# A change to a kernel

A Trainium2 kernel in Tile. Each change is traced through the code before it is run; then its result is given, and at the end why.

## The inputs

The reference program's inputs, by name, type and shape:

~~~text
L0_attn_x: float32 [2, 2048, 256]
L0_attn_Wq: float32 [3, 256, 256]
L0_attn_bq: float32 [3, 256]
L0_attn_Wk: float32 [3, 256, 256]
L0_attn_bk: float32 [3, 256]
L0_attn_Wv: float32 [3, 256, 256]
L0_attn_bv: float32 [3, 256]
L0_attn_Wo: float32 [3, 256, 256]
L0_attn_bo: float32 [3, 256]
L0_attn_omega: float32 [3, 16, 8]
L0_attn_ln1_g: float32 [3, 256]
L0_attn_ln1_b: float32 [3, 256]
L0_attn_ln2_g: float32 [3, 256]
L0_attn_ln2_b: float32 [3, 256]
L0_attn_W1: float32 [3, 256, 1024]
L0_attn_bf1: float32 [3, 1024]
L0_attn_W2: float32 [3, 1024, 256]
L0_attn_bf2: float32 [3, 256]
L0_ffn_wqkv: float32 [2, 256, 1536]
L0_ffn_q_scale: float32 [2, 64]
L0_ffn_k_scale: float32 [2, 64]
L0_ffn_wo: float32 [2, 512, 256]
L0_ffn_ln_g: float32 [2, 256]
L0_ffn_ln_b: float32 [2, 256]
L0_ffn_w1: float32 [2, 256, 1364]
L0_ffn_b1: float32 [2, 1364]
L0_ffn_w2: float32 [2, 682, 256]
L0_ffn_b2: float32 [2, 256]
L0_c: float32 [2, 256]
L0_wmod: float32 [256, 1536]
~~~

## The kernel

This version passes the check below. Parts that the changes do not touch are left out, as marked.

~~~python
from contextlib import ExitStack
import concourse.bass as bass
import concourse.tile as tile
from concourse import mybir
from concourse._compat import with_exitstack
F32 = mybir.dt.float32
AF = mybir.ActivationFunctionType
ALU = mybir.AluOpType
AX = mybir.AxisListType
PSUM = bass.MemoryType.PSUM
P = 128
KT = 2
TB = 512
NCH = TB // P
TA = 256
NCA = TA // P
EPS = 1e-5
C_ID, C_CAUS, C_MEAN, C_NH, C_HM, C_HM2, C_WIN, C_END = 0, 128, 256, 384, 512, 520, 536, 792
V_C = 0
V_A = 4
VA = {"bq": 0, "bk": 2, "bo": 4, "g1": 6, "b1": 8, "g2": 10, "b2": 12, "bf1": 14, "bf2": 22}
VA_N = 24
V_F = V_A + 3 * VA_N
VF = {"lg": 0, "lb": 2, "b1a": 4, "b1g": 10, "b2": 16}
VF_N = 18
V_END = V_F + 2 * VF_N
HID_CH = [114] * 5 + [112]
@with_exitstack
def block_kernel(ctx: ExitStack, tc: tile.TileContext, t: dict, out: bass.AP):
    nc = tc.nc
    x_in = t["x"]
    B, S, D = x_in.shape
    NB = S // TB
    LA = t["Wq"].shape[0]
    DFF = t["W1"].shape[2]
    NF = DFF // P
    LF = t["wqkv"].shape[0]
    INNER = t["wo"].shape[1]
    HID = t["w2"].shape[1]
    NH = 8
    HD = 17
    const = ctx.enter_context(tc.tile_pool(name="const", bufs=1))
    xres = ctx.enter_context(tc.tile_pool(name="xres", bufs=B * NB))
    cst = const.tile([P, C_END], F32, name="cst")
    nc.sync.dma_start(cst, t["consts"])
    vec = const.tile([P, V_END], F32, name="vec")
    nc.sync.dma_start(vec, t["vecs"])
    ident = cst[:, C_ID : C_ID + P]
    caus = cst[:, C_CAUS : C_CAUS + P]
    mean_w = cst[:, C_MEAN : C_MEAN + P]
    nhalf = cst[:, C_NH : C_NH + P]
    hmask = cst[:, C_HM : C_HM + 8]
    hm2 = cst[:, C_HM2 : C_HM2 + 16]
    win = cst[:, C_WIN : C_WIN + 256]
    eps_t = const.tile([P, 1], F32, name="eps_t")
    nc.gpsimd.memset(eps_t, EPS)
    mhalf = const.tile([P, 16], F32, name="mhalf")
    nc.gpsimd.memset(mhalf, -0.5)
    mod = const.tile([P, 6, KT, B], F32, name="mod")
    omt = const.tile([P, LA, 8, 2, 8], F32, name="omt")
    bvb = const.tile([P, LA, D], F32, name="bvb")
    nc.gpsimd.dma_start(bvb, t["bv"].partition_broadcast(P))
    nc.scalar.preload_act_table_set("natural_log_exp_and_others")
    def in_turns(ahead, a, b):
        for _ in range(ahead):
            next(a, None)
        live = [a, b]
        while live:
            live = [g for g in live if next(g, live) is not live]
    def pipelined(chains, lag):
        chains, live = iter(chains), []
        while True:
# ... lines 73 to 78 left out
            for e in list(live):
                e[1] += 1
                if next(e[0], live) is live:
                    live.remove(e)
    def layer_norm(src, dst, gain, bias, psum_tile, work, rpool):
        n = src.shape[2]
        def mean_of(v, name):
            m = psum_tile(name)[:, :n]
            for kt in range(KT):
                nc.tensor.matmul(m, mean_w, v[:, kt, :], start=(kt == 0), stop=(kt == KT - 1))
            return m
        mean = mean_of(src, "mean")
        d = work.tile([P, KT, n], F32, tag="w4", name="ln_d")
        nc.vector.tensor_tensor(d, src, mean.unsqueeze(1).to_broadcast([P, KT, n]), ALU.subtract)
        sq = work.tile([P, KT, n], F32, tag="w4", name="ln_sq")
        nc.scalar.activation(sq, d, AF.Square)
        yield
        var = mean_of(sq, "var")
        rs = rpool.tile([P, n], F32, tag="rs", name="ln_rs")
        nc.scalar.activation(rs, var, AF.Ln, bias=eps_t)
        nc.scalar.activation(rs, rs, AF.Exp, scale=-0.5)
        nc.vector.tensor_tensor(d, d, rs.unsqueeze(1).to_broadcast([P, KT, n]), ALU.mult)
        for kt in range(KT):
            nc.vector.tensor_scalar(dst[kt], d[:, kt, :], gain(kt), bias(kt), ALU.mult, ALU.add)
    xT = {}
    with ExitStack() as c1:
        wp = c1.enter_context(tc.tile_pool(name="wA", bufs=1))
        psum = c1.enter_context(tc.tile_pool(name="psA", bufs=1, space=PSUM))
        def mm_tile(name):
            return psum.tile([P, TB], F32, tag="mm", name=name, bufs=2)
        def sm_tile(name):
            return psum.tile([P, 16 * HD], F32, tag="sm", name=name, bufs=2)
        with tc.tile_pool(name="pro", bufs=1) as pro:
            wmod = pro.tile([P, KT, 6 * D], F32, name="wmod")
            nc.scalar.dma_start(wmod, t["wmod"].rearrange("(k p) n -> p k n", p=P))
            om_rep = pro.tile([P, LA, 8], F32, name="om_rep")
            for h in range(8):
                nc.gpsimd.dma_start(om_rep[16 * h : 16 * h + 16], t["omega"].rearrange("l d m -> d l m"))
            W = {}
            for l in range(LA):
                for n, (name, kts, width) in enumerate(
                    (("Wq", KT, D), ("Wk", KT, D), ("Wv", KT, D), ("Wo", KT, D), ("W1", KT, DFF), ("W2", NF, D))
                ):
                    w = wp.tile([P, kts, width], F32, name=f"{name}{l}")
                    (nc.sync if n % 2 else nc.scalar).dma_start(
                        w, t[name][l].rearrange("(k p) n -> p k n", p=P)
                    )
                    W[name, l] = w
            cv = vec[:, V_C : V_C + KT * B]
            sg = pro.tile([P, KT * B], F32, name="sg")
            nc.scalar.activation(sg, cv, AF.Exp, scale=-1.0)
            nc.vector.tensor_scalar(sg, sg, 1.0, None, ALU.add)
            nc.vector.reciprocal(sg, sg)
            nc.vector.tensor_tensor(sg, sg, cv, ALU.mult)
            pm = mm_tile("pm")
            for m in range(6 * KT):
# ... lines 135 to 145 left out
            for i in (2, 5):
                sgn = pro.tile([P, KT, B], F32, name=f"sgn{i}")
                nc.vector.tensor_scalar(sgn, mod[:, i], 0.0, 2.0, ALU.is_ge, ALU.mult)
                nc.vector.tensor_scalar(sgn, sgn, -1.0, None, ALU.add)
                neg = pro.tile([P, KT, B], F32, name=f"neg{i}")
                nc.vector.tensor_scalar(neg, mod[:, i], -1.0, None, ALU.mult)
                nc.vector.tensor_tensor(neg, neg, mod[:, i], ALU.max)
                nc.vector.tensor_scalar(neg, neg, 0.25, None, ALU.max)
                nc.vector.tensor_tensor(mod[:, i], sgn, neg, ALU.mult)
            for l in range(LA):
                nc.vector.tensor_tensor(
                    omt[:, l].rearrange("p h s m -> p (h s) m"),
                    om_rep[:, l, :].unsqueeze(1).to_broadcast([P, 16, 8]),
                    hm2.unsqueeze(2).to_broadcast([P, 16, 8]),
                    ALU.mult,
                )
        hp = c1.enter_context(tc.tile_pool(name="hA", bufs=4))
        work = c1.enter_context(tc.tile_pool(name="workA", bufs=5))
        rp = c1.enter_context(tc.tile_pool(name="rA", bufs=2))
        fp = c1.enter_context(tc.tile_pool(name="featA", bufs=2))
        sp = c1.enter_context(tc.tile_pool(name="smallA", bufs=2))
        def load_block(b, n):
            xin = work.tile([P, NCA, D], F32, tag="w4", name="xin")
            nc.sync.dma_start(
                xin, x_in[b, n * TA : (n + 1) * TA, :].rearrange("(c p) d -> p c d", p=P)
            )
            at = n * TA % TB
            if at == 0:
                xT[b, n * TA // TB] = xres.tile([P, KT, TB], F32, tag="x", name=f"x_{b}_{n}")
            xt = xT[b, n * TA // TB][:, :, at : at + TA]
            tp = mm_tile("xtp").rearrange("p (k c) -> p k c", k=KT)
            for kt in range(KT):
                for c in range(NCA):
                    nc.tensor.transpose(
                        tp[:, kt, c * P : (c + 1) * P], xin[:, c, kt * P : (kt + 1) * P], ident
                    )
            nc.scalar.copy(xt, tp)
            return xt
        state = {}
        def favor_layer(b, n, l, h):
            va = V_A + l * VA_N
            def v(name, i=0):
                return vec[:, va + VA[name] + i : va + VA[name] + i + 1]
            om = omt[:, l].rearrange("p h s m -> p (h s m)")
            xs, xq = {}, {}
            for wn, bn in (("Wq", "bq"), ("Wk", "bk")):
                pq = mm_tile("pq").rearrange("p (g c) -> p g c", g=KT)
                for g in range(KT):
                    for kt in range(KT):
                        nc.tensor.matmul(
                            pq[:, g, :],
                            W[wn, l][:, kt, g * P : (g + 1) * P],
# ... lines 198 to 201 left out
                xs[wn] = fp.tile([P, KT, TA], F32, tag=f"xs{wn}", name="xs")
                for g in range(KT):
                    nc.vector.tensor_scalar(xs[wn][:, g, :], pq[:, g, :], v(bn, g), 0.5, ALU.add, ALU.mult)
                xq[wn] = fp.tile([P, KT, TA], F32, tag=f"xq{wn}", name="xq")
                nc.scalar.activation(xq[wn], xs[wn], AF.Square)
            yield
            feat = []
            for wn in ("Wq", "Wk"):
                pu = mm_tile("pu").rearrange("p (g c) -> p g c", g=KT)
                for g in range(KT):
                    nc.tensor.matmul(pu[:, g, :], om, xs[wn][:, g, :], start=True, stop=False)
                    nc.tensor.matmul(pu[:, g, :], nhalf, xq[wn][:, g, :], start=False, stop=True)
                ft = fp.tile([P, KT, TA], F32, tag=f"f{wn}", name="ft")
                nc.scalar.activation(ft, pu, AF.Exp)
                feat.append(ft)
            qf, kf = feat
            pk = mm_tile("pk").rearrange("p (c g f) -> p c g f", c=NCA, g=KT)
            for c in range(NCA):
                for g in range(KT):
                    cs = slice(c * P, (c + 1) * P)
                    nc.tensor.matmul(pk[:, c, g, :], xs["Wk"][:, g, cs], om, start=True, stop=False)
                    nc.tensor.matmul(pk[:, c, g, :], xq["Wk"][:, g, cs], nhalf, start=False, stop=True)
            ktm = fp.tile([P, NCA, KT, P], F32, tag="ktm", name="ktm")
            nc.scalar.activation(ktm, pk, AF.Exp)
            yield
            aT = fp.tile([P, KT, TA], F32, tag="aT", name="aT", bufs=1)
            for c in range(NCA):
                cs = slice(c * P, (c + 1) * P)
                pv = sm_tile("pv")
                for kt in range(KT):
                    nc.tensor.matmul(
                        pv[:, :D], h[:, kt, cs], W["Wv", l][:, kt, :], start=(kt == 0), stop=(kt == KT - 1)
                    )
                va_t = sp.tile([P, 16, HD], F32, tag="vaug", name="vaug", bufs=3)
                nc.gpsimd.memset(va_t[:, :, 16:17], 1.0)
                nc.vector.tensor_tensor(
                    va_t[:, :, :16],
                    pv[:, :D].rearrange("p (h d) -> p h d", h=16),
                    bvb[:, l, :].rearrange("p (h d) -> p h d", h=16),
                    ALU.add,
                )
                vflat = va_t.rearrange("p h d -> p (h d)")
                att = []
                for g in range(KT):
                    qe = sp.tile([P, 8, P], F32, tag="qe", name="qe")
                    nc.gpsimd.tensor_tensor(
                        qe,
                        qf[:, g, cs].unsqueeze(1).to_broadcast([P, 8, P]),
                        hmask.unsqueeze(2).to_broadcast([P, 8, P]),
                        ALU.mult,
                    )
                    for hh in range(2):
                        sc = psum.tile([P, 4, P], F32, tag="sc", name="sc", bufs=2)
                        nc.tensor.matmul(
                            sc, kf[:, g, cs], qe[:, 4 * hh : 4 * hh + 4, :], start=True, stop=True
                        )
                        am = sp.tile([P, 4, P], F32, tag="att", name="att", bufs=5)
                        nc.vector.tensor_tensor(
                            am, sc, caus.unsqueeze(1).to_broadcast([P, 4, P]), ALU.mult
                        )
                        att.append(am)
                    yield
                st = state.get((b, l))
                nd = sm_tile("nd").rearrange("p (h d) -> p h d", h=16)
                for g in range(KT):
                    if st is not None:
                        nc.tensor.matmul(
                            nd[:, 8 * g : 8 * g + 8, :].rearrange("p h d -> p (h d)"),
                            qf[:, g, cs],
                            st[:, g * 8 * HD : (g + 1) * 8 * HD],
                            start=True,
                            stop=False,
                        )
                    for j in range(8):
                        hd = 8 * g + j
                        nc.tensor.matmul(
                            nd[:, hd, :],
                            att[hd // 4][:, hd % 4, :],
                            va_t[:, hd, :],
                            start=st is None,
                            stop=(st is None or j == 7),
                        )
                if (n + 1) * TA < S or c < NCA - 1:
                    su = sm_tile("su")
                    for g in range(KT):
                        gs = slice(g * 8 * HD, (g + 1) * 8 * HD)
                        nc.tensor.matmul(su[:, gs], ktm[:, c, g, :], vflat[:, gs], start=True, stop=True)
                    new = sp.tile([P, 16 * HD], F32, tag=f"st{b}{l}", name="st")
                    nc.vector.tensor_tensor(
                        new.rearrange("p (g h d) -> p g h d", g=KT, h=8),
                        su.rearrange("p (g h d) -> p g h d", g=KT, h=8),
                        hmask.unsqueeze(1).unsqueeze(3).to_broadcast([P, KT, 8, HD]),
                        ALU.mult,
                    )
                    if st is not None:
                        nc.vector.tensor_tensor(new, new, st, ALU.add)
                    state[b, l] = new
                rd = sp.tile([P, 16], F32, tag="rd", name="rd")
                nc.vector.tensor_scalar(rd.unsqueeze(2), nd[:, :, 16:17], 16e-6, None, ALU.add)
                nc.vector.reciprocal(rd, rd)
                a = sp.tile([P, D], F32, tag="a", name="a")
                nc.vector.tensor_tensor(
                    a.rearrange("p (h d) -> p h d", h=16),
                    nd[:, :, :16],
                    rd.unsqueeze(2).to_broadcast([P, 16, 16]),
                    ALU.mult,
                )
                yield
                pt = sm_tile("pt")
                for kt in range(KT):
                    nc.tensor.transpose(pt[:, kt * P : (kt + 1) * P], a[:, kt * P : (kt + 1) * P], ident)
                nc.scalar.copy(aT[:, :, cs], pt[:, : KT * P].rearrange("p (k c) -> p k c", k=KT))
            yield
            s = work.tile([P, KT, TA], F32, tag="w4", name="s1")
            po = mm_tile("po").rearrange("p (m c) -> p m c", m=KT)
            for m in range(KT):
                for kt in range(KT):
                    nc.tensor.matmul(
                        po[:, m, :],
                        W["Wo", l][:, kt, m * P : (m + 1) * P],
                        aT[:, kt, :],
                        start=(kt == 0),
                        stop=(kt == KT - 1),
                    )
            for m in range(KT):
                nc.vector.scalar_tensor_tensor(
                    s[:, m, :], po[:, m, :], v("bo", m), h[:, m, :], ALU.add, ALU.add
                )
            yield
            h1 = hp.tile([P, KT, TA], F32, tag="h1", name="h1", bufs=3)
            yield from layer_norm(
                s, [h1[:, 0, :], h1[:, 1, :]], lambda k: v("g1", k), lambda k: v("b1", k), mm_tile, work, rp
            )
            yield
            acc = [psum.tile([P, TA], F32, tag="acc", name=f"acc{m}", bufs=2) for m in range(KT)]
            fr = {}
            for f in range(NF + 1):
                if f < NF:
                    pf = psum.tile([P, TA], F32, tag="sc", name="pf", bufs=2)
                    for kt in range(KT):
                        nc.tensor.matmul(
                            pf,
                            W["W1", l][:, kt, f * P : (f + 1) * P],
                            h1[:, kt, :],
                            start=(kt == 0),
                            stop=(kt == KT - 1),
                        )
                    fr[f] = fp.tile([P, TA], F32, tag="fr", name="fr", bufs=3)
                    nc.scalar.activation(fr[f], pf, AF.Relu, bias=v("bf1", f))
                if f > 0:
                    for m in range(KT):
                        nc.tensor.matmul(
                            acc[m],
                            W["W2", l][:, f - 1, m * P : (m + 1) * P],
                            fr[f - 1],
                            start=(f == 1),
                            stop=(f == NF),
                        )
                if f % 2:
                    yield
            s = work.tile([P, KT, TA], F32, tag="w4", name="s2")
            for m in range(KT):
                nc.vector.scalar_tensor_tensor(
                    s[:, m, :], acc[m], v("bf2", m), h1[:, m, :], ALU.add, ALU.add
                )
            yield
            h2 = hp.tile([P, KT, TA], F32, tag="h", name="h2")
            yield from layer_norm(
                s, [h2[:, 0, :], h2[:, 1, :]], lambda k: v("g2", k), lambda k: v("b2", k), mm_tile, work, rp
            )
            return h2
        def favor_stack(b):
            for n in range(S // TA):
                xt = load_block(b, n)
                yield
                h = hp.tile([P, KT, TA], F32, tag="h", name="h0")
                yield from layer_norm(
                    xt,
                    [h[:, 0, :], h[:, 1, :]],
                    lambda k: mod[:, 1, k, b : b + 1],
                    lambda k: mod[:, 0, k, b : b + 1],
                    mm_tile,
                    work,
                    rp,
                )
                yield
                for l in range(LA):
                    h = yield from favor_layer(b, n, l, h)
                    yield
                for kt in range(KT):
                    nc.vector.scalar_tensor_tensor(
                        xt[:, kt, :], h[:, kt, :], mod[:, 2, kt, b : b + 1], xt[:, kt, :], ALU.mult, ALU.add
                    )
        in_turns(9, favor_stack(0), favor_stack(1))
    with ExitStack() as c2:
        strm = c2.enter_context(tc.tile_pool(name="strm", bufs=B * NB + 1))
        hnp = c2.enter_context(tc.tile_pool(name="hn", bufs=2))
        wp = c2.enter_context(tc.tile_pool(name="wF", bufs=1))
        work = c2.enter_context(tc.tile_pool(name="workF", bufs=8))
        rp = c2.enter_context(tc.tile_pool(name="rF", bufs=2))
        ap_ = c2.enter_context(tc.tile_pool(name="attF", bufs=2))
        psum = c2.enter_context(tc.tile_pool(name="psF", bufs=1, space=PSUM))
        def mm2(name):
            return psum.tile([P, TB], F32, tag="mm", name=name, bufs=3)
        def new_stream(b, n, before):
            s = strm.tile([P, 2 * TB + 1], F32, tag="s", name=f"s_{b}_{n}")
            if before is None:
                nc.gpsimd.memset(s[:, TB : TB + 1], 0.0)
            else:
                nc.gpsimd.tensor_copy(s[:, TB : TB + 1], before[:, 2 * TB : 2 * TB + 1])
            return s
        def rows(s):
            return [s[:, :TB], s[:, TB + 1 :]]
        cur = {}
        def enter(b, n):
            s = new_stream(b, n, cur.get((b, n - 1)))
            cur[b, n] = s
            yield from layer_norm(
                xT[b, n],
                rows(s),
                lambda k: mod[:, 4, k, b : b + 1],
                lambda k: mod[:, 3, k, b : b + 1],
                mm2,
                work,
                rp,
            )
        pipelined([enter(b, n) for n in range(NB) for b in range(B)], 1)
        for l in range(LF):
            vf = V_F + l * VF_N
            def v(name, i=0, rows_=P, vf=vf):
                return vec[:rows_, vf + VF[name] + i : vf + VF[name] + i + 1]
            wqkv = wp.tile([P, KT, 3 * INNER], F32, tag="wqkv", name="wqkv")
            nc.sync.dma_start(wqkv, t["wqkv"][l].rearrange("(k p) n -> p k n", p=P))
            wo = wp.tile([P, INNER // P, D], F32, tag="wo", name="wo")
            nc.scalar.dma_start(wo, t["wo"][l].rearrange("(k p) n -> p k n", p=P))
            rc = wp.tile([P, S // P, 2, 64], F32, tag="rc", name="rc")
            nc.sync.dma_start(rc, t["rope_c"])
            rsn = wp.tile([P, S // P, 2, 64], F32, tag="rsn", name="rsn")
            nc.scalar.dma_start(rsn, t["rope_s"])
            qks = wp.tile([P, 2, 64], F32, tag="qks", name="qks")
            nc.gpsimd.dma_start(qks[:, 0, :], t["q_scale"][l].partition_broadcast(P))
            nc.gpsimd.dma_start(qks[:, 1, :], t["k_scale"][l].partition_broadcast(P))
            w1 = wp.tile([P, KT, 2 * HID], F32, tag="w1", name="w1")
            nc.sync.dma_start(w1, t["w1"][l].rearrange("(k p) n -> p k n", p=P))
            w2 = wp.tile([HID_CH[0], len(HID_CH), D], F32, tag="w2", name="w2")
# ... lines 447 to 463 left out
            def attn_tile(b, n, c):
                s = cur[b, n]
                ti = n * NCH + c
                qk = work.tile([P, 2, NH, 64], F32, tag="w4", name="qk")
                vt = ap_.tile([P, INNER], F32, tag="v", name="vt", bufs=3)
# ... lines 469 to 482 left out
                sq = work.tile([P, 2 * NH, 64], F32, tag="w4", name="sq")
                nc.scalar.activation(sq, qk.rearrange("p i h d -> p (i h) d"), AF.Square)
                ss = ap_.tile([P, 2 * NH], F32, tag="ss", name="ss")
# ... lines 486 to 488 left out
                rot = work.tile([P, 2, NH, 64], F32, tag="w4", name="rot")
# ... lines 490 to 504 left out
                qT = ap_.tile([P, NH // 2, P], F32, tag="qT", name="qT")
                kT = ap_.tile([P, NH // 2, P], F32, tag="kT", name="kT", bufs=3)
                for i, dst in ((0, qT), (1, kT)):
                    tp = psum.tile([P, TB], F32, tag="tr", name="tp", bufs=2)
# ... lines 509 to 524 left out
                mx = ap_.tile([P, NH], F32, tag="mx", name="mx")
                sm = ap_.tile([P, NH], F32, tag="sum", name="sum")
                av = psum.tile([P, NH, 64], F32, tag="av", name="av", bufs=1)
                probs = []
                for hg in range(2):
                    pm = work.tile([P, 4, nj * P], F32, tag="w4", name="pm")
                    probs.append(pm)
                    sp_ = psum.tile([P, 2, TB], F32, tag="sim", name="sim", bufs=1)
# ... lines 533 to 569 left out
                for hg in range(2):
                    pm = probs[hg]
                    for h2 in range(2):
                        hd0 = 4 * hg + 2 * h2
                        tp = psum.tile([P, TB], F32, tag="tr", name="ptp", bufs=2)
# ... lines 575 to 580 left out
                        pT = ap_.tile([P, TB], F32, tag="pT", name="pT", bufs=3)
# ... lines 582 to 599 left out
                ot = ap_.tile([P, INNER], F32, tag="ot", name="ot")
# ... lines 601 to 607 left out
                tp = psum.tile([P, TB], F32, tag="tr", name="otp", bufs=2)
                for k in range(INNER // P):
                    nc.tensor.transpose(tp[:, k * P : (k + 1) * P], ot[:, k * P : (k + 1) * P], ident)
                oT = ap_.tile([P, TB], F32, tag="oT", name="oT")
# ... lines 612 to 631 left out
            def mlp_block(b, n):
                y = mid[b, n]
                hb = hnp.tile([P, KT, TB], F32, tag="hn", name="hn")
# ... lines 635 to 644 left out
                acc = psum.tile([P, KT, TB], F32, tag="sim", name="acc", bufs=1)
                ge = {}
                for f in range(len(HID_CH) + 1):
                    if f < len(HID_CH):
                        w, o = HID_CH[f], f * HID_CH[0]
                        pg = psum.tile([P, TB], F32, tag="tr", name="pg", bufs=2)
# ... lines 651 to 660 left out
                        ge[f] = ap_.tile([HID_CH[0], TB], F32, tag="pT", name="ge", bufs=3)
# ... lines 662 to 665 left out
                    if f > 0:
                        w = HID_CH[f - 1]
                        for m in range(KT):
                            nc.tensor.matmul(
                                acc[:, m, :],
                                w2[:w, f - 1, m * P : (m + 1) * P],
                                ge[f - 1][:w, :],
                                start=(f == 1),
                                stop=(f == len(HID_CH)),
                            )
                    yield
                last = l == LF - 1
                if not last:
                    z = new_stream(b, n, nxt.get((b, n - 1)))
                    zr = rows(z)
                else:
                    z = work.tile([P, KT, TB], F32, tag="w4", name="z")
                    zr = [z[:, 0, :], z[:, 1, :]]
                for m in range(KT):
                    nc.vector.scalar_tensor_tensor(
                        zr[m], acc[:, m, :], v("b2", m), rows(y)[m], ALU.add, ALU.add
                    )
                nxt[b, n] = z
                if last:
                    for m in range(KT):
                        nc.vector.scalar_tensor_tensor(
                            zr[m], zr[m], mod[:, 5, m, b : b + 1], xT[b, n][:, m, :], ALU.mult, ALU.add
                        )
                    res = work.tile([P, NCH, D], F32, tag="w4", name="res")
                    for c2_ in range(NCH // 2):
                        tp = psum.tile([P, 2, D], F32, tag="tr", name="ztp", bufs=2)
                        for u in range(2):
                            c = 2 * c2_ + u
                            for m in range(KT):
                                nc.tensor.transpose(
                                    tp[:, u, m * P : (m + 1) * P], zr[m][:, c * P : (c + 1) * P], ident
                                )
                        nc.scalar.copy(res[:, 2 * c2_ : 2 * c2_ + 2, :], tp)
                    nc.sync.dma_start(
                        out[b, n * TB : (n + 1) * TB, :].rearrange("(c p) d -> p c d", p=P), res
                    )
            pipelined([mlp_block(b, n) for b in range(B) for n in range(NB)], 6)
            cur = nxt
_PLAIN = {
    "x": "L0_attn_x",
    "Wq": "L0_attn_Wq",
    "Wk": "L0_attn_Wk",
    "Wv": "L0_attn_Wv",
    "Wo": "L0_attn_Wo",
    "W1": "L0_attn_W1",
# ... lines 716 to 725 left out
}
def _consts():
    import numpy as np
    c = np.zeros((P, C_END), np.float32)
# ... lines 730 to 739 left out
    return c
def _rope(S, dh=64, window=128):
    import numpy as np
    f = np.float32
# ... lines 744 to 757 left out
    return out
def _vecs(inp):
    import numpy as np
    v = np.zeros((P, V_END), np.float32)
    def put(col, a, width=P):
        for k in range(0, len(a), width):
            part = a[k : k + width]
            v[: len(part), col + k // width] = part
    c = inp["L0_c"]
    for kt in range(KT):
# ... lines 768 to 786 left out
def kernel(**inputs):
# ... lines 788 to 796 left out
    args = {
        k: nc.dram_tensor(f"in_{k}_dram", a.shape, mybir.dt.from_np(a.dtype), kind="ExternalInput").ap()
# ... lines 799 to 801 left out
    out = nc.dram_tensor("out_0_dram", shape, F32, kind="ExternalOutput").ap()
# ... lines 803 to 807 left out
~~~

## The check

Each version is built for the chip and then run in the instruction-level simulator with its race detector on. The run must end, and the outputs must be finite and agree with the reference within bounds. A version can fail by a data race, a semaphore race, a deadlock, NaN or inf, wrong values, a read of memory that it has not written, or a refusal by the build. The simulator fills memory that was never written with NaN and refuses most reads of bytes that still belong to an earlier tile. Tile gives a tile its slot at its first write; tiles of one tag take their slots in the order in which the code first writes them, while other ready work may be reordered; a deadlock over slots is found when the kernel is built.

## Change 1, to the kernel above

~~~diff
--- before.py
+++ after.py
@@ -38,9 +38,8 @@
     INNER = t["wo"].shape[1]
     HID = t["w2"].shape[1]
     NH = 8
-    HD = 17
     const = ctx.enter_context(tc.tile_pool(name="const", bufs=1))
-    xres = ctx.enter_context(tc.tile_pool(name="xres", bufs=B * NB))
+    xdram = ctx.enter_context(tc.tile_pool(name="xdram", bufs=1, space=bass.MemoryType.DRAM))
     cst = const.tile([P, C_END], F32, name="cst")
     nc.sync.dma_start(cst, t["consts"])
     vec = const.tile([P, V_END], F32, name="vec")
@@ -100,14 +99,16 @@
         nc.vector.tensor_tensor(d, d, rs.unsqueeze(1).to_broadcast([P, KT, n]), ALU.mult)
         for kt in range(KT):
             nc.vector.tensor_scalar(dst[kt], d[:, kt, :], gain(kt), bias(kt), ALU.mult, ALU.add)
-    xT = {}
+    xT = {
+        (b, n): xdram.tile([P, KT, TB], F32, tag=f"x{b}{n}", name=f"x{b}{n}")
+        for b in range(B)
+        for n in range(NB)
+    }
     with ExitStack() as c1:
         wp = c1.enter_context(tc.tile_pool(name="wA", bufs=1))
         psum = c1.enter_context(tc.tile_pool(name="psA", bufs=1, space=PSUM))
         def mm_tile(name):
             return psum.tile([P, TB], F32, tag="mm", name=name, bufs=2)
-        def sm_tile(name):
-            return psum.tile([P, 16 * HD], F32, tag="sm", name=name, bufs=2)
         with tc.tile_pool(name="pro", bufs=1) as pro:
             wmod = pro.tile([P, KT, 6 * D], F32, name="wmod")
             nc.scalar.dma_start(wmod, t["wmod"].rearrange("(k p) n -> p k n", p=P))
@@ -169,10 +170,7 @@
             nc.sync.dma_start(
                 xin, x_in[b, n * TA : (n + 1) * TA, :].rearrange("(c p) d -> p c d", p=P)
             )
-            at = n * TA % TB
-            if at == 0:
-                xT[b, n * TA // TB] = xres.tile([P, KT, TB], F32, tag="x", name=f"x_{b}_{n}")
-            xt = xT[b, n * TA // TB][:, :, at : at + TA]
+            xt = hp.tile([P, KT, TA], F32, tag="xt", name="xt", bufs=3)
             tp = mm_tile("xtp").rearrange("p (k c) -> p k c", k=KT)
             for kt in range(KT):
                 for c in range(NCA):
@@ -182,6 +180,17 @@
             nc.scalar.copy(xt, tp)
             return xt
         state = {}
+        zsum = {}
+        zeros = rp.tile([P, TA], F32, tag="zeros", name="zeros", bufs=1)
+        nc.gpsimd.memset(zeros, 0.0)
+        par = rp.tile([P, 2], F32, tag="par", name="par", bufs=1)
+        nc.vector.tensor_reduce(par, hmask.rearrange("p (i q) -> p q i", q=2), AX.X, ALU.add)
+        vpads = [
+            rp.tile([P, NCA, 8, 4, 16], F32, tag=f"vp{i}", name=f"vp{i}", bufs=1) for i in range(2)
+        ]
+        for vp in vpads:
+            nc.gpsimd.memset(vp, 0.0)
+        turn = [0]
         def favor_layer(b, n, l, h):
             va = V_A + l * VA_N
             def v(name, i=0):
@@ -215,102 +224,149 @@
                 nc.scalar.activation(ft, pu, AF.Exp)
                 feat.append(ft)
             qf, kf = feat
-            pk = mm_tile("pk").rearrange("p (c g f) -> p c g f", c=NCA, g=KT)
+            qe = sp.tile([P, KT, 2, TA], F32, tag="qe", name="qe")
+            for q in range(2):
+                nc.vector.tensor_scalar(qe[:, :, q, :], qf, par[:, q : q + 1], None, ALU.mult)
+            pv = mm_tile("pv").rearrange("p (c d) -> p c d", c=NCA)
+            for c in range(NCA):
+                for kt in range(KT):
+                    nc.tensor.matmul(
+                        pv[:, c, :],
+                        h[:, kt, c * P : (c + 1) * P],
+                        W["Wv", l][:, kt, :],
+                        start=(kt == 0),
+                        stop=(kt == KT - 1),
+                    )
+            vp = vpads[turn[0] % len(vpads)]
+            turn[0] += 1
+            for c in range(NCA):
+                nc.vector.tensor_tensor(
+                    vp[:, c, :, 0::3, :],
+                    pv[:, c, :].rearrange("p (i q d) -> p i q d", q=2, d=16),
+                    bvb[:, l, :].rearrange("p (i q d) -> p i q d", q=2, d=16),
+                    ALU.add,
+                )
+            yield
+            z = fp.tile([P, KT, TA], F32, tag="z", name="z")
+            zb = zsum.get((b, l))
+            for g in range(KT):
+                nc.vector.tensor_tensor_scan(
+                    z[:, g, :],
+                    kf[:, g, :],
+                    zeros,
+                    0.0 if zb is None else zb[:, g : g + 1],
+                    ALU.add,
+                    ALU.add,
+                )
+            zsum[b, l] = sp.tile([P, KT], F32, tag=f"z{b}{l}", name="zl")
+            nc.gpsimd.tensor_copy(zsum[b, l].unsqueeze(2), z[:, :, TA - 1 : TA])
+            nc.gpsimd.tensor_tensor(z, qf, z, ALU.mult)
+            tk = mm_tile("tk").rearrange("p (c g f) -> p c g f", c=NCA, g=KT)
             for c in range(NCA):
                 for g in range(KT):
-                    cs = slice(c * P, (c + 1) * P)
-                    nc.tensor.matmul(pk[:, c, g, :], xs["Wk"][:, g, cs], om, start=True, stop=False)
-                    nc.tensor.matmul(pk[:, c, g, :], xq["Wk"][:, g, cs], nhalf, start=False, stop=True)
+                    nc.tensor.transpose(tk[:, c, g, :], kf[:, g, c * P : (c + 1) * P], ident)
             ktm = fp.tile([P, NCA, KT, P], F32, tag="ktm", name="ktm")
-            nc.scalar.activation(ktm, pk, AF.Exp)
+            nc.scalar.copy(ktm, tk)
+            def scores(c):
+                cs = slice(c * P, (c + 1) * P)
+                scs = [psum.tile([P, KT, 2, P], F32, tag="sc", name="sc", bufs=4) for _ in range(4)]
+                for g in range(KT):
+                    for i in range(4):
+                        rs_ = slice(32 * i, 32 * i + 32)
+                        nc.tensor.matmul(
+                            scs[i][:, g], kf[rs_, g, cs], qe[rs_, g, :, cs], start=True, stop=True
+                        )
+                out_ = []
+                for i in range(4):
+                    am = sp.tile([P, 2 * KT, P], F32, tag="att", name="att", bufs=8)
+                    nc.vector.tensor_tensor(
+                        am,
+                        scs[i].rearrange("p g q c -> p (g q) c"),
+                        caus.unsqueeze(1).to_broadcast([P, 2 * KT, P]),
+                        ALU.mult,
+                    )
+                    out_.append(am)
+                return out_
+            att = [scores(0)]
             yield
-            aT = fp.tile([P, KT, TA], F32, tag="aT", name="aT", bufs=1)
+            su = mm_tile("su").rearrange("p (c g f) -> p c g f", c=NCA, g=KT)
+            for c in range(NCA):
+                for g in range(KT):
+                    nc.tensor.matmul(
+                        su[:, c, g, :],
+                        ktm[:, c, g, :],
+                        vp[:, c, 4 * g : 4 * g + 4, 0::3, :],
+                        start=True,
+                        stop=True,
+                    )
+            sm = sp.tile([P, NCA, KT, P], F32, tag="sum", name="sum")
+            nc.vector.tensor_tensor(
+                sm.rearrange("p c g (h d) -> p (c g) h d", h=8),
+                su.rearrange("p c g (h d) -> p (c g) h d", h=8),
+                hmask.unsqueeze(1).unsqueeze(3).to_broadcast([P, NCA * KT, 8, 16]),
+                ALU.mult,
+            )
+            states = [state.get((b, l))]
+            for c in range(NCA):
+                if states[c] is None:
+                    new = sp.tile([P, KT, P], F32, tag="stm", name="st")
+                    nc.gpsimd.tensor_copy(new, sm[:, c])
+                    states.append(new)
+                else:
+                    tag = f"st{b}{l}" if c == NCA - 1 else "stm"
+                    new = sp.tile([P, KT, P], F32, tag=tag, name="st")
+                    nc.gpsimd.tensor_tensor(new, states[c], sm[:, c], ALU.add)
+                    states.append(new)
+            state[b, l] = states[NCA]
+            att.append(scores(1))
+            den = mm_tile("den")[:, : NCA * 16].rearrange("p (c h) -> p c h", c=NCA)
+            for c in range(NCA):
+                for g in range(KT):
+                    nc.tensor.matmul(
+                        den[:, c, 8 * g : 8 * g + 8],
+                        z[:, g, c * P : (c + 1) * P],
+                        hmask,
+                        start=True,
+                        stop=True,
+                    )
+            rd = sp.tile([P, NCA, 16], F32, tag="rd", name="rd")
+            nc.vector.tensor_scalar(rd, den, 16e-6, None, ALU.add)
+            nc.vector.reciprocal(rd, rd)
+            rr = sp.tile([P, NCA * KT, P], F32, tag="rr", name="rr", bufs=1)
+            nc.vector.tensor_copy(
+                rr.rearrange("p a (h d) -> p (a h) d", d=16),
+                rd.rearrange("p c h -> p (c h)").unsqueeze(2).to_broadcast([P, NCA * 16, 16]),
+            )
+            yield
+            nd = psum.tile([P, KT, TA], F32, tag="nd", name="nd", bufs=1)
             for c in range(NCA):
                 cs = slice(c * P, (c + 1) * P)
-                pv = sm_tile("pv")
-                for kt in range(KT):
-                    nc.tensor.matmul(
-                        pv[:, :D], h[:, kt, cs], W["Wv", l][:, kt, :], start=(kt == 0), stop=(kt == KT - 1)
-                    )
-                va_t = sp.tile([P, 16, HD], F32, tag="vaug", name="vaug", bufs=3)
-                nc.gpsimd.memset(va_t[:, :, 16:17], 1.0)
-                nc.vector.tensor_tensor(
-                    va_t[:, :, :16],
-                    pv[:, :D].rearrange("p (h d) -> p h d", h=16),
-                    bvb[:, l, :].rearrange("p (h d) -> p h d", h=16),
-                    ALU.add,
-                )
-                vflat = va_t.rearrange("p h d -> p (h d)")
-                att = []
-                for g in range(KT):
-                    qe = sp.tile([P, 8, P], F32, tag="qe", name="qe")
-                    nc.gpsimd.tensor_tensor(
-                        qe,
-                        qf[:, g, cs].unsqueeze(1).to_broadcast([P, 8, P]),
-                        hmask.unsqueeze(2).to_broadcast([P, 8, P]),
-                        ALU.mult,
-                    )
-                    for hh in range(2):
-                        sc = psum.tile([P, 4, P], F32, tag="sc", name="sc", bufs=2)
-                        nc.tensor.matmul(
-                            sc, kf[:, g, cs], qe[:, 4 * hh : 4 * hh + 4, :], start=True, stop=True
-                        )
-                        am = sp.tile([P, 4, P], F32, tag="att", name="att", bufs=5)
-                        nc.vector.tensor_tensor(
-                            am, sc, caus.unsqueeze(1).to_broadcast([P, 4, P]), ALU.mult
-                        )
-                        att.append(am)
-                    yield
-                st = state.get((b, l))
-                nd = sm_tile("nd").rearrange("p (h d) -> p h d", h=16)
+                st = states[c]
                 for g in range(KT):
                     if st is not None:
                         nc.tensor.matmul(
-                            nd[:, 8 * g : 8 * g + 8, :].rearrange("p h d -> p (h d)"),
-                            qf[:, g, cs],
-                            st[:, g * 8 * HD : (g + 1) * 8 * HD],
-                            start=True,
-                            stop=False,
-                        )
-                    for j in range(8):
-                        hd = 8 * g + j
-                        nc.tensor.matmul(
-                            nd[:, hd, :],
-                            att[hd // 4][:, hd % 4, :],
-                            va_t[:, hd, :],
-                            start=st is None,
-                            stop=(st is None or j == 7),
-                        )
-                if (n + 1) * TA < S or c < NCA - 1:
-                    su = sm_tile("su")
-                    for g in range(KT):
-                        gs = slice(g * 8 * HD, (g + 1) * 8 * HD)
-                        nc.tensor.matmul(su[:, gs], ktm[:, c, g, :], vflat[:, gs], start=True, stop=True)
-                    new = sp.tile([P, 16 * HD], F32, tag=f"st{b}{l}", name="st")
-                    nc.vector.tensor_tensor(
-                        new.rearrange("p (g h d) -> p g h d", g=KT, h=8),
-                        su.rearrange("p (g h d) -> p g h d", g=KT, h=8),
-                        hmask.unsqueeze(1).unsqueeze(3).to_broadcast([P, KT, 8, HD]),
-                        ALU.mult,
-                    )
-                    if st is not None:
-                        nc.vector.tensor_tensor(new, new, st, ALU.add)
-                    state[b, l] = new
-                rd = sp.tile([P, 16], F32, tag="rd", name="rd")
-                nc.vector.tensor_scalar(rd.unsqueeze(2), nd[:, :, 16:17], 16e-6, None, ALU.add)
-                nc.vector.reciprocal(rd, rd)
-                a = sp.tile([P, D], F32, tag="a", name="a")
-                nc.vector.tensor_tensor(
-                    a.rearrange("p (h d) -> p h d", h=16),
-                    nd[:, :, :16],
-                    rd.unsqueeze(2).to_broadcast([P, 16, 16]),
-                    ALU.mult,
-                )
-                yield
-                pt = sm_tile("pt")
-                for kt in range(KT):
-                    nc.tensor.transpose(pt[:, kt * P : (kt + 1) * P], a[:, kt * P : (kt + 1) * P], ident)
-                nc.scalar.copy(aT[:, :, cs], pt[:, : KT * P].rearrange("p (k c) -> p k c", k=KT))
+                            nd[:, g, cs], st[:, g, :], qf[:, g, cs], start=True, stop=False,
+                            skip_group_check=True,
+                        )
+                    for q in range(2):
+                        for i in range(4):
+                            nc.tensor.matmul(
+                                nd[32 * i : 32 * i + 32, g, cs],
+                                vp[:, c, 4 * g + i, 2 * q : 2 * q + 2, :],
+                                att[c][i][:, 2 * g + q, :],
+                                start=(st is None and q == 0),
+                                stop=(q == 1),
+                                skip_group_check=True,
+                                tile_position=(0, 32 * i),
+                            )
+            rt = mm_tile("rt").rearrange("p (g c) -> p g c", g=KT)
+            for c in range(NCA):
+                for g in range(KT):
+                    nc.tensor.transpose(rt[:, g, c * P : (c + 1) * P], rr[:, c * KT + g, :], ident)
+            rb = fp.tile([P, KT, TA], F32, tag="rb", name="rb")
+            nc.scalar.copy(rb, rt)
+            aT = fp.tile([P, KT, TA], F32, tag="aT", name="aT", bufs=1)
+            nc.vector.tensor_tensor(aT, nd, rb, ALU.mult)
             yield
             s = work.tile([P, KT, TA], F32, tag="w4", name="s1")
             po = mm_tile("po").rearrange("p (m c) -> p m c", m=KT)
@@ -333,11 +389,11 @@
                 s, [h1[:, 0, :], h1[:, 1, :]], lambda k: v("g1", k), lambda k: v("b1", k), mm_tile, work, rp
             )
             yield
-            acc = [psum.tile([P, TA], F32, tag="acc", name=f"acc{m}", bufs=2) for m in range(KT)]
+            acc = psum.tile([P, KT, TA], F32, tag="acc", name="acc", bufs=1)
             fr = {}
             for f in range(NF + 1):
                 if f < NF:
-                    pf = psum.tile([P, TA], F32, tag="sc", name="pf", bufs=2)
+                    pf = psum.tile([P, TA], F32, tag="sc", name="pf", bufs=4)
                     for kt in range(KT):
                         nc.tensor.matmul(
                             pf,
@@ -351,18 +407,19 @@
                 if f > 0:
                     for m in range(KT):
                         nc.tensor.matmul(
-                            acc[m],
+                            acc[:, m, :],
                             W["W2", l][:, f - 1, m * P : (m + 1) * P],
                             fr[f - 1],
-                            start=(f == 1),
+                            start=(f == 1 and m == 0),
                             stop=(f == NF),
+                            skip_group_check=True,
                         )
                 if f % 2:
                     yield
             s = work.tile([P, KT, TA], F32, tag="w4", name="s2")
             for m in range(KT):
                 nc.vector.scalar_tensor_tensor(
-                    s[:, m, :], acc[m], v("bf2", m), h1[:, m, :], ALU.add, ALU.add
+                    s[:, m, :], acc[:, m, :], v("bf2", m), h1[:, m, :], ALU.add, ALU.add
                 )
             yield
             h2 = hp.tile([P, KT, TA], F32, tag="h", name="h2")
@@ -392,6 +449,8 @@
                     nc.vector.scalar_tensor_tensor(
                         xt[:, kt, :], h[:, kt, :], mod[:, 2, kt, b : b + 1], xt[:, kt, :], ALU.mult, ALU.add
                     )
+                at = n * TA % TB
+                nc.sync.dma_start(xT[b, n * TA // TB][:, :, at : at + TA], xt)
         in_turns(9, favor_stack(0), favor_stack(1))
     with ExitStack() as c2:
         strm = c2.enter_context(tc.tile_pool(name="strm", bufs=B * NB + 1))
@@ -416,8 +475,10 @@
         def enter(b, n):
             s = new_stream(b, n, cur.get((b, n - 1)))
             cur[b, n] = s
+            xt = work.tile([P, KT, TB], F32, tag="w4", name="xt")
+            nc.sync.dma_start(xt, xT[b, n])
             yield from layer_norm(
-                xT[b, n],
+                xt,
                 rows(s),
                 lambda k: mod[:, 4, k, b : b + 1],
                 lambda k: mod[:, 3, k, b : b + 1],
@@ -687,9 +748,11 @@
                     )
                 nxt[b, n] = z
                 if last:
+                    xt = work.tile([P, KT, TB], F32, tag="w4", name="xl")
+                    nc.sync.dma_start(xt, xT[b, n])
                     for m in range(KT):
                         nc.vector.scalar_tensor_tensor(
-                            zr[m], zr[m], mod[:, 5, m, b : b + 1], xT[b, n][:, m, :], ALU.mult, ALU.add
+                            zr[m], zr[m], mod[:, 5, m, b : b + 1], xt[:, m, :], ALU.mult, ALU.add
                         )
                     res = work.tile([P, NCH, D], F32, tag="w4", name="res")
                     for c2_ in range(NCH // 2):
~~~

### Trace

1. Hunks in diff order.
 - `HD` and the SBUF pool `xres` go; a DRAM pool `xdram` (bufs=1) arrives.
 - `xT` becomes a dict of DRAM tiles, tag `x{b}{n}`; `sm_tile` goes.
 - `load_block` writes `xt` from `hp`, 3 slots.
 - New residents: `zeros`, `par`, two `vpads` and the counter `turn`.
 - `favor_layer`: new `qe`, `pv`, `z`, `tk`, `scores`, `su`, `sm`, states, `den`, `rr`, `nd`, `rt`, `rb`, `aT`; `sc` has 4 slots, `att` 8.
 - `acc` becomes one bank with a single start; `pf` uses `sc` bufs=4.
 - `favor_stack` stores `xt` to DRAM; `enter` and `mlp_block` load it into `w4`.

2. PSUM in phase one. `mm` is 2 x 2048 B, `sc` is [2,2,128] x 4 = 2048 B x 4, `nd` 2048 B and `acc` 2048 B. That is 2+4+1+1 = 8 banks, exactly the number there is.

3. SBUF in phase one is near full, so bytes, with LA=3, B=2, D=256, DFF=1024.
 - const: 3168+448+32+64+96+1536+3072 = 8416.
 - wA: 3 x 24576 = 73728.
 - hA: (4+3+3) x 2048 = 20480. workA: 10240.
 - rA: 2048+1024+32+8192 = 11296.
 - featA: 16384 (xs, xq) + 8192 (f) + 4096 (z) + 4096 (ktm) + 4096 (rb) + 2048 (aT) + 3072 (fr) = 41984.
 - smallA: qe 8192, att 16384, sum 4096, stm 2048, six st tags 12288, z tags 384, rd 256, rr 2048 = 45696.
 - Sum: 211840. The Trainium skill's SBUF page leaves about 208 KiB, so about 1,000 B stay free. `pro` has closed by then. It fits because `xres` has gone.

4. Row tiles in `scores`. `kf[rs_, g, cs]` and `qe[rs_, g, :, cs]` both start at partition 32i with K=32. Could two row tiles write one bank? Row group i writes only `scs[i]`, a tile and bank of its own; g=0 and g=1 share that bank but come from the same row group. A later tenant of the slot waits for the Vector read into `am`. Start partition 96 is among the positions that the skill's TensorE page names. Output is [128,2,128], matching the moving operand.

5. Head arithmetic. Partition 32i+16q belongs to head 2i+q of group g. `par[:, q]` sums `hmask` columns of parity q, so `qe[..., q, :]` keeps one of the two heads in a 32-row strip. `att[c][i][:, 2g+q, :]` is therefore head 8g+2i+q, keys on partitions. `0::3` on a dim of 4 picks slots 0 and 3. For q=0 the stationary slice is slots 0,1 (values, zeros); for q=1 slots 2,3 (zeros, values). Slots 1 and 2 are zeroed by `nc.gpsimd.memset(vp, 0.0)` and never rewritten. Output rows 32i..32i+15 get head 2i, the next 16 get head 2i+1.

6. `nd` flags, n=0, c=0 (`st is None`): g=0, q=0 issues four `start=True`, each clearing only its own quadrant; q=1 adds. g=1 starts anew, clearing bits of the g=0 columns, but those are complete. At c=1 the full-width `st` matmul starts, clearing all four quadrants, then eight `start=False` matmuls add. A middle block does this for both chunks. No start falls between the parts of an open group. Column tiles write disjoint quadrants, all from row 0, so no row-tile conflict arises.

7. `acc`: at f=1, m=0 starts and clears the whole bank; m=1 finds its bits clear and overwrites. From f=2 both add, through f=8. The PSUM page of the skill describes this idiom, with disjoint columns. TensorE instructions in one bank keep queue order.

8. Denominator. The scan gives (kf + state) + 0, inclusive of the current token, seeded 0.0 or with `zb`. `zsum` is copied from column 255 before `nc.gpsimd.tensor_tensor(z, qf, z, ALU.mult)`; the copy's read of `z` orders it before that write. `den` sums over 16 features per head through `hmask`. `rr` index (c*2+g)*8+h equals the flattened `rd` index c*16+8g+h. Transposed, it lines up with `nd` as [16h+d, token]. The same epsilon 16e-6 is added.

9. States. `su` takes `vp[:, c, 4g:4g+4, 0::3, :]`, 4x2x16 = 128 columns in head order; the mask leaves the block diagonal. `states[0]` is the earlier block's, `states[1]` includes chunk 0, `states[2]` is carried. c=0 uses `states[0]`, c=1 uses `states[1]`. Right for first, middle and last blocks. The last block's carried tile is written but unread, harmless. GPSIMD touches only SBUF here (`sm`, `z`, `kf` derived).

10. Could two chains exhaust `att`? Segments per layer, counted by yields with NF=8: 5 through `aT`, 1 for `s1`, 2 for the norm, 4 in the loop, then 3 more: 15. `att` is live over segments 2 to 4 (from 0). Chain a is 9 ahead: when a is at 2..4, b is at 8..10, or at 11..13 of the last layer when a has crossed a block. b at 2..4 meets a at 11..13. The 8 slots are never demanded by both. `acc`, one slot, live 8..12: b then sees a at 2..6, or at -1..3 over the boundary. No cycle.

11. Other tags. Every `mm` tile is consumed within its segment. `stm` has 2 slots and each chain holds at most one. `nd`, `rr` and `aT` are held by one chain at a time; `aT` reaches only the next segment. The two `vpads` are reused after two turns, past segment 4 of the earlier holder, and tracked accesses order the rewrite.

12. DRAM residual. Both halves, at=0 and at=256, are stored after the last update of `xt`; `enter` loads all 512 columns from the same tile, so Tile waits for both stores. `hp` slot reuse waits for the store's read. In phase two the extra `w4` tile in `enter` dies at the subtraction, giving few of 8 slots; `xl`, `z` and `res` share one segment. The rest of `mlp_block` and `pipelined` is left out.

13. New operands. `nd` x `rb` and `pv` + `bvb` have one PSUM input each. `den` and `tk` use fp32 PSUM. The unflattened moving operand of `su` and the stationary [128,2,16] have the right counts (128 and 32); whether the builder wants equal ranks is not printed, nor is the argument order of `tensor_reduce`. The Trainium skill does not say.

14. Weighing: no printed line shows a fault. The riskiest access is the shared-bank `nd` accumulation across column tiles, closed by `start=(st is None and q == 0)` after each group completes. The SBUF margin of about 1,000 B and builder checks remain as lesser doubts. The forecast is a pass.

Verdict before the run: it passes the check (chance of passing: 77 in 100).

### Result

The version passed the check. It also gave the right result on a Trainium2 chip.

## Why change 1 passed

A near version was refused by the build:

~~~text
AssertionError: matmul: the stationary operand (lhsT) lowers to [[32, 128], [1, 8], [0, 16]], which must be a [K, M] pattern with exactly one free dimension (got 3 dims including the partition dim); slice or rearrange lhsT so its free dims merge (the compiler back end: "RHS AP can only have one free dimension")
  line 447, in block_kernel: in_turns(9, favor_stack(0), favor_stack(1))
  line 65, in in_turns: next(a, None)
  line 441, in favor_stack: h = yield from favor_layer(b, n, l, h)
  line 356, in favor_layer: nc.tensor.transpose(
~~~

From that version to this one (the hunks that bear on the fault; 11 others are left out):

~~~diff
--- before.py
+++ after.py
@@ -329,4 +333,9 @@
             nc.vector.tensor_scalar(rd, den, 16e-6, None, ALU.add)
             nc.vector.reciprocal(rd, rd)
+            rr = sp.tile([P, NCA * KT, P], F32, tag="rr", name="rr", bufs=1)
+            nc.vector.tensor_copy(
+                rr.rearrange("p a (h d) -> p (a h) d", d=16),
+                rd.rearrange("p c h -> p (c h)").unsqueeze(2).to_broadcast([P, NCA * 16, 16]),
+            )
             yield
             nd = psum.tile([P, KT, TA], F32, tag="nd", name="nd", bufs=1)
@@ -354,9 +363,5 @@
             for c in range(NCA):
                 for g in range(KT):
-                    nc.tensor.transpose(
-                        rt[:, g, c * P : (c + 1) * P],
-                        rd[:, c, 8 * g : 8 * g + 8].unsqueeze(2).to_broadcast([P, 8, 16]),
-                        ident,
-                    )
+                    nc.tensor.transpose(rt[:, g, c * P : (c + 1) * P], rr[:, c * KT + g, :], ident)
             rb = fp.tile([P, KT, TA], F32, tag="rb", name="rb")
             nc.scalar.copy(rb, rt)
~~~

The place most exposed to the build was the transpose that turns the reciprocals into `rt`. Its data operand is the stationary one, and the near version gave it `rd[:, c, 8 * g : 8 * g + 8].unsqueeze(2).to_broadcast([P, 8, 16])`. The message shows the lowering as `[[32, 128], [1, 8], [0, 16]]`: the step-0 dim cannot merge with the step-1 dim, and the stationary operand must have "exactly one free dimension". That rule comes from the message.

Here a Vector `tensor_copy` writes the repeated values into `rr`, and the transpose reads `rr[:, c * KT + g, :]`, 128 elements at step 1. The copy keeps the order: row `c * KT + g`, column 16h+d, holds `rd[:, c, 8 * g + h]`.

The other structured stationary operand, `vp[:, c, 4 * g + i, 2 * q : 2 * q + 2, :]`, has steps 16 and 1 with counts 2 and 16, so it merges into 32 contiguous elements. The gapped `vp[:, c, 4 * g : 4 * g + 4, 0::3, :]` in `su` is the moving operand, to which the message's rule does not apply. The near version stopped in the build, so its numerical result was not run.

The trace in hindsight. Steps 8 and 13 bear most on the result. Step 8 confirmed the element order of `rr` but did not see why the copy must exist. Step 13 counted the stationary slice as 32 and asked about "equal ranks", a guess beside the actual rule, which is a single free dimension after merging; the recount of `vp` steps closes it. The pass settles the open doubts of step 13 and the SBUF margin: the sum recounts to 211840 B, about 1,000 B under the limit of about 212,800. Step 12 rested partly on left-out lines of `mlp_block` and `pipelined`.

To carry over. When a change feeds a sliced or broadcast view to a matmul or transpose as its stationary operand, write out its steps and counts and check that the free dims merge into one; a step-0 repeat beside a real dim does not.
